# A change to a kernel

A Trainium2 kernel in raw Bass. Each change is traced through the code before it is run; then its result is given, and at the end why.

## The inputs

From the reference program:

~~~python
kernel_name = 'mk_gps_d1_gnn_r16_367c94'
~~~

The reference program's inputs, by name, type and shape:

~~~text
x: float32 [6250, 256]
src: int32 [100000]
dst: int32 [100000]
edge_weight: float32 [100000]
L0_gnn_W: float32 [256, 256]
L0_gnn_b: float32 [256]
L0_gnn_gamma: float32 [256]
L0_gnn_beta: float32 [256]
L0_mix_Wq: float32 [256, 256]
L0_mix_Wkv: float32 [512, 256]
L0_mix_Wproj: float32 [256, 256]
L0_mix_bproj: float32 [256]
L0_ffn_gate_w: float32 [256, 16]
L0_ffn_gate_b: float32 [16]
L0_ffn_w1: float32 [16, 256, 512]
L0_ffn_b1: float32 [16, 512]
L0_ffn_w2: float32 [16, 512, 256]
L0_ffn_b2: float32 [16, 256]
L0_ffn_gamma: float32 [256]
L0_ffn_beta: float32 [256]
~~~

## The kernel

This version passes the check below. Parts that the changes do not touch are left out, as marked.

~~~python
import math
from contextlib import ExitStack
import concourse.bass as bass
import numpy as np
from concourse import mybir
N = 6250
E = 100000
D = 256
P = 128
NT = 49
NP = NT * P
LASTN = N - 48 * P
# ... lines 13 to 65 left out
NH = 4
NEARLY = 8
# ... lines 68 to 73 left out
def plan():
# ... lines 75 to 78 left out
    steps = [Step() for _ in range(max(G, astep[-1] + 2))]
# ... lines 80 to 118 left out
    def wait_ge(self, name, value):
        if value > self.had.get(name, 0):
            self.had[name] = value
            self.eng.wait_ge(self.sems[name], value)
class Own:
    def __init__(self, on, name):
        self.on, self.name, self.n = on, name, 0
    def then(self, ins):
        self.n += 1
        ins.then_inc(self.on.sems[self.name], 1)
        return self.n
    def wait_ge(self, value):
        self.on.wait_ge(self.name, value)
def build(nc, A, out):
# ... lines 133 to 150 left out
    S = Sems()
# ... lines 152 to 186 left out
    ident = sb("ident", [P, P], f32)
# ... lines 188 to 196 left out
    ctk = sb("ctk", [P, 2, 132], f32)
    rows3 = sb("rows3", [P, 3, 256], f32)
    beta = sb("beta", [P, 256], f32)
    bankr = sb("bank", [98, 1040], bf16)
    bank = bankr[0:80, :]
    boffrow = bankr[96:98, 0:784].bitcast(i32)
    cbrow = bankr[96:97, 784:980].bitcast(i32).rearrange("a (t k) -> a t k", k=2)
    sel = sb("sel", [80, EXP], bf16)
    iota16 = sb("iota16", [P, EXP], u32)
    tailt = sb("tailt", [P, EXP], f32)
    head = sb("head", [P, EXP], f32)
    base0 = sb("base0", [P, EXP], f32)
    seen_tail = sb("seen_tail", [P, 2, EXP], f32)
    stat = sb("stat", [P, 6, NT], f32)
    dg = sb("dg", [P, 3, NT], f32)
    sdeg = sb("sdeg", [P, NT], f32)
    lastv = sb("lastv", [P, 4], f32)
    keep = sb("keep", [P, 2], f32)
    flag = sb("flag", [1, 4], i32)
    small = sb("small", [P, 2, 96], f32)
    isml = sb("isml", [P, 4, 64], f32)
    ismf = isml[:, :, :].rearrange("p a b -> p (a b)")
    pre, prei = ismf[:, 0:96], ismf[:, 96:128].bitcast(i32)
    imax = sb("imax", [P, 4, 8], u32)
    ioff = sb("ioff", [1, 4, 4], i32)
    pairs = sb("pairs", [P, 4, 32], f32)
    fullb = sb("fullb", [P, EXP], f32)
    bad16 = sb("bad16", [P, 1], f16)[:, :]
    cbt = sb("cbt", [NT, 2], f32)
    cbi = sb("cbi", [NT, 2], i32)[:, :]
    tailoff = sb("tailoff", [1, EXP], i32)
    gmax = sb("gmax", [P, 2, 8], f32)
    gidx = sb("gidx", [P, 2, 8], u32)
    gm = sb("gm", [P, 2, EXP], f16)
    gsel = sb("gsel", [P, 2, EXP], f32)
    slot = sb("slot", [P, NT, 2], i32)
    gate_w = sb("gate_w", [P, NT, 2], f32)
    empty2 = sb("empty2", [P, 2], f32)
    eps = sb("eps", [P, 1], f32)
    ones2 = sb("ones2", [2, 1], f32)
    join = sb("join", [1, 4], f32)
    pscr = sb("pscr", [1, 2], f32)
    zl16 = sb("zl16", [P, 16], f16)
    MISC = 6400
    misc = sb("misc", [P, MISC], f32)
    misc16 = misc[:, :].bitcast(f16)
    pos = [0]
    def cut(n):
# ... lines 245 to 251 stand in the diff
    ih = [cut(512).bitcast(f16)]
# ... lines 253 to 259 stand in the diff
    rowa = [cut(256) for _ in range(2)]
    assert pos[0] <= MISC, pos[0]
    izt.append(xr[0].bitcast(f16))
    ih.append(misc16[:, 2 * 768:2 * 768 + 1024])
    def hk(t):
        return rawslot[:, 15, 256 * t:256 * t + 256] if t < NEARLY else hkr[t % NH]
    agg = ctx.enter_context(nc.psum_tensor("agg", [P, 1536], f32))
    QT, IT, GB, OB, H = (ctx.enter_context(nc.psum_tensor(n, [P, 512], f32)) for n in ("QT", "IT", "GB", "OB", "H"))
    def ab(t):
        return agg[:, 512 * (t % 3):512 * (t % 3) + 512]
    ytab = dram("ytab", [2 * NP, 512], f16)
    xtd = dram("xtd", [P, NT * 256], f32)
    xsave = dram("xsave", [P, NT * 256], f32)
    disp = dram("disp", [DROWS, ROW], f32)
    ytok = dram("ytok", [DROWS, 256], i32)
    zpd = dram("zpd", [NP, 256], f32)
    zd = dram("zd", [NP, 256], f32)
    growd = dram("growd", [98, 8], i32)
    trowd = dram("trowd", [NT, 2], i32)
    x3 = A["x_pt"].rearrange("p (t c) -> p t c", c=256)
    rstd, nm, tA, tB = (stat[:, i, :] for i in range(4))
    mva = stat[:, 4:6, :].rearrange("p a b -> p (a b)").rearrange("p (t c) -> p t c", c=2)
    deg, dup, ddn = (dg[:, i, :] for i in range(3))
    dsti = ringf[:, 0:784].bitcast(i32)
    c0i = ringf[:, 784:1569].bitcast(i32)
    wf = ringf[:, 1570:2354]
    shr = ringf[:, 2354:3138].bitcast(i32)
    shr2 = ringf[:, 3138:3922].bitcast(i32)
    cmi = ringf[:, 3922:4706].bitcast(i32)
    d1 = ringf[:, 4706:5490]
    spot = at_ + 3 * CC + 2
    eqb = big16[:, 2 * spot:2 * spot + 896].rearrange("p (j w k) -> p j w k", w=8, k=4)
    fbn = small[:, :, :].rearrange("p a b -> p (a b)")[:, 72:96].rearrange("p (t c) -> p t c", c=6)
    bns = big[:, spot + 448:spot + 532].rearrange("p (a b c) -> p a b c", a=2, c=6)
    ohf = oh[:, :, :, :, :, :].rearrange("p a b c d e -> p (a b c d e)")
    arel, brel = ohf[:, 0:784], ohf[:, 784:1568]
    cmf = ohf[:, 1568:3136].bitcast(f32)
    cmp_ = ohf[:, 3136:3920]
    ybuf = [d1[:, 0:256], d1[:, 256:512]]
    a0b = big[:, spot + 532:spot + 630]
    sel8 = big[0:16, spot + 640:spot + 768]
    dmq = big[:, spot + 768:spot + 880]
    mask16 = big[:, spot + 880:spot + 896]
    sel32 = big[0:80, spot + 896:spot + 912]
    assert spot + 912 <= 32768 and 5490 <= 256 * R
    thr, rb0 = cbt[:, 0:1], cbt[:, 1:2]
# ... lines 306 to 506 left out
        sm, st = isml[:, 0, :], rawslot[:, 13, :]
# ... lines 508 to 512 left out
                def then(ins):
                    n[0] += 1
                    ins.then_inc(S["spare_dve"], 1)
                    e.wait_ge(S["spare_dve"], n[0])
# ... lines 517 to 535 left out
    def spare_act(e):
        f = settled(e)
        st = rawslot[:, 13, :]
        with e.If(f):
            spare_idle(e)
            for i in range(SPARE):
                e.wait_ge(S["spare_sp"], i * SLD + 48)
                for u in range(4):
                    hi_o, lo_o, raw = wparts(14, st, u)
                    e.activation(hi_o, raw, ACT.Copy, scale=16.0).then_inc(S["spare_act"], 1)
                e.wait_ge(S["spare_pe"], i * SPE + 1)
                e.activation(izt[0][:, 0:256], IT[:, 0:256], ACT.Copy).then_inc(S["spare_act"], 1)
# ... lines 548 to 550 left out
                e.activation(iy[0], OB[:, 0:256], ACT.Copy).then_inc(S["spare_act"], 1)
    def spare_pe(e):
# ... lines 553 to 556 left out
        with e.If(f):
            spare_idle(e)
            for i in range(SPARE):
# ... lines 560 to 562 left out
                for h in range(2):
                    m_ = e.transpose(IT[:, h * 128:h * 128 + 128], itrow[0][:, h * 128:h * 128 + 128], ident[:, :])
# ... lines 565 to 604 left out
    def final_sp(e, on):
# ... lines 606 to 619 left out
        on.wait_ge("k3", NT)
# ... lines 621 to 643 left out
    def final_dve(e, on, own):
        then = own.then
        on.wait_ge("ld_tok", 16 * 13)
        for p, ts in enumerate(PIECES):
# ... lines 648 to 671 left out
            x = then(e.scalar_tensor_tensor(tA[0:n, r], tB[0:n, r], -0.5, tB[0:n, r], ALU.mult, ALU.mult))
            own.wait_ge(x)
            x = then(e.scalar_tensor_tensor(tA[0:n, r], mva[0:n, r, 1], 1e-5, tA[0:n, r], ALU.add, ALU.mult))
            own.wait_ge(x)
            x = then(e.scalar_tensor_tensor(rstd[0:n, r], tA[0:n, r], 1.5, tB[0:n, r], ALU.add, ALU.mult))
# ... lines 677 to 681 left out
    def final_act(e, on):
        for p, ts in enumerate(PIECES):
            n, r = frows(ts[0]), slice(ts[0], ts[-1] + 1)
            on.wait_ge("fdve", ts[-1] + 1)
            e.activation(tA[0:n, r], mva[0:n, r, 1], ACT.Ln, bias=eps[0:n, :]).then_inc(S["fact"], 1)
            on.wait_ge("fact", 2 * p + 1)
            e.activation(tB[0:n, r], tA[0:n, r], ACT.Exp, scale=-0.5).then_inc(S["fact"], 1)
    GR = 98
    with ctx:
        blk = ctx.enter_context(nc.Block())
        @blk.sync
        def _(e):
            on = Waits(e, S)
            e.dma_start(dsti, A["dstT"]).then_inc(S["ld_dst"], 16)
            e.dma_start(prei[0:GR, 0:9], A["c0g"]).then_inc(S["ld_gr"], 16)
            e.dma_start(pre[0:GR, 0:24], A["grt"]).then_inc(S["ld_gr"], 16)
            e.dma_start(a0b, A["a0b"]).then_inc(S["ld_gr"], 16)
            e.dma_start(cbt[:, :], A["cbt"]).then_inc(S["ld_gr"], 16)
            e.dma_start(c0i, A["c0b"]).then_inc(S["ld_c0"], 16)
            e.dma_start(wf, A["wT"]).then_inc(S["ld_w"], 16)
            e.dma_start(iota[:, :, :], A["iota"]).then_inc(S["ld_iota"], 16)
            e.dma_start(ones16[:, :], A["ones16"]).then_inc(S["ld_iota"], 16)
            for i in range(7):
                e.dma_start(xa[:, 7 * i:7 * i + 7, 0:256], x3[:, 7 * i:7 * i + 7, :]).then_inc(S[f"ld_x{(0, 1, 2, 3, 3, 4, 4)[i]}"], 16)
                if i == 0:
                    e.dma_start(sel8, A["sel8"]).then_inc(S["ld_bank"], 16)
                    e.dma_start(mask16, A["mask16"]).then_inc(S["ld_bank"], 16)
                if i == 2:
                    e.dma_start(braw, A["biasraw"]).then_inc(S["ld_bank"], 16)
                    e.dma_start(sel32, A["sel"]).then_inc(S["ld_bank"], 16)
                    e.dma_start(rows3[:, :, :], A["rows3"]).then_inc(S["ld_bank"], 16)
            for o_, n in ((src[:, :], "srcT"), (ident[:, :], "ident"), (ident16[:, :], "ident16"), (iota_hi[:, :], "iotahi")):
                e.dma_start(o_, A[n]).then_inc(S["ld_ring"], 16)
            slow_deg_sp(e)
            e.dma_start(wkv, A["WkvT"]).then_inc(S["ld_ring"], 16)
            e.dma_start(bmask, A["bmask"]).then_inc(S["ld_ring"], 16)
            for i in range(7):
                on.wait_ge("lo_dve", sum(map(len, DVE_LO[:i + 1])))
                on.wait_ge("lo_pool", sum(map(len, POOL_LO[:i + 1])))
                e.dma_start(ytab[0:NP, :].rearrange("(t p) c -> p t c", p=P)[:, 7 * i:7 * i + 7, :],
                            yhl[:, 7 * i:7 * i + 7, :]).then_inc(S["st_y"], 16)
            on.wait_ge("dve_mid", 4)
            e.dma_start(growd[:, 0:8], prei[0:GR, 24:32]).then_inc(S["ld_row"], 16)
            e.dma_start(trowd, cbi).then_inc(S["ld_row"], 16)
            for o_, n in ((wpj[:, :, :], "WprojT"), (wq[:, :, :], "WqT"), (wg[:, :, :], "Wg"), (gw[:, :, :], "gw"),
                          (tri[:, :], "tri"), (iota16[:, :], "iota16"), (empty2[:, :], "empty2"), (tailt[:, :], "tail0"),
                          (head[:, :], "tail0"), (base0[:, :], "tail0"), (lastv[:, :], "lastv"), (beta[:, :], "beta")):
                e.dma_start(o_, A[n]).then_inc(S["ld_tok"], 16)
            on.wait_ge("ld_row", 32)
            e.dma_start(boffrow, growd.rearrange("(a g) k -> a (g k)", a=2)).then_inc(S["ld_row"], 16)
            e.dma_start(cbrow, trowd.unsqueeze(0)).then_inc(S["ld_row"], 16)
            slow_agg_sp(e)
            on.wait_ge("st_y", 16 * 7)
            on.wait_ge("flag", 1)
            half = e.value_load(flag[0:1, 1:2], min_val=0, max_val=NP)
            def self_rows(t):
                on.wait_ge("init", t - 1)
                e.dma_start(selfr[:, t % 2, :], ytab[bass.ds(half + t * P, P), :]).then_inc(S[f"selfr{t % 2}"], 16)
# ... lines 740 to 751 stand in the diff
                if n >= 7:
                    on.wait_ge("ctk", 1)
                if n == 14:
                    on.wait_ge("k3", NEARLY)
                for h, name in enumerate(("w1p", "w2p")):
                    on.wait_ge("wlo", 4 * (n - 1) + 2 * h + 2 if n < 15 else 4 * n)
                    e.dma_start(wraw(n, h), A[name][x]).then_inc(S[f"ld_wt{h}"], 16)
            def z_out(t):
                on.wait_ge("k4", t + 1)
                e.dma_start(zpd[t * P:t * P + P, :], rowa[t % 2][:, 0:256]).then_inc(S[f"st_z{t % 2}"], 16)
                on.wait_ge("kb", t + 1)
                e.dma_start(zd[t * P:t * P + P, :], zb[t % 2]).then_inc(S[f"st_z{t % 2}"], 16)
            def dispatched(t):
                on.wait_ge("fill", 16 * 2)
                on.wait_ge(f"sc0_{t % 2}", 16 * (t // 2 + 1))
                on.wait_ge(f"sc1_{t % 2}", 16 * (t // 2 + 1))
                if t:
                    on.wait_ge(f"sc0_{(t - 1) % 2}", 16 * ((t - 1) // 2 + 1))
                    on.wait_ge(f"sc1_{(t - 1) % 2}", 16 * ((t - 1) // 2 + 1))
            yregs = [e.alloc_register(name=f"ya{i}") for i in range(8)]
            def block(k):
                return e.snap(yregs[k % 8], min_val=0, max_val=DROWS - P)
            def item_rows(k):
                on.wait_ge("itp", k - 2)
                if k < ND:
                    dispatched(SEEN[k // 2])
                    on.wait_ge("wlo", 4 * EXP)
                    on.wait_ge("pick", k // 2 + 1)
                    e.reg_load(yregs[k % 8:k % 8 + 1], ioff[0:1, k // 2 % 4, k % 2:k % 2 + 1])
                else:
                    on.wait_ge("left", 1)
                    e.reg_load(yregs[k % 8:k % 8 + 1], tailoff[0:1, k - ND:k - ND + 1])
                e.dma_start(itrow[k % 3], disp[bass.ds(block(k), P), :]).then_inc(S[f"it{k % 3}"], 16)
            def item_store(k):
                on.wait_ge("iout", k + 1)
                if k >= ND:
                    for j in range(2):
                        on.wait_ge(f"sm{j}", 16 * len(range(j, ND, 2)))
                e.dma_start(ytok[bass.ds(block(k), P), :], iy[k % 2].bitcast(i32)).then_inc(S[f"sm{k % 2}"], 16)
            self_rows(0)
            self_rows(1)
            selfs = 2
            for t in range(CTX0):
                xt_out(t)
            e.dma_start(disp[0:EXP * CAP, :].rearrange("(x p) c -> x p c", p=CAP)[:, 0:P, :],
                        A["zrows"][0:EXP * P, :].rearrange("(x p) c -> x p c", p=P)).then_inc(S["fill"], 16)
            e.dma_start(disp[EMPTY:EMPTY + 2 * P, :], A["zrows"][0:2 * P, :]).then_inc(S["fill"], 16)
            for i, s in enumerate(STEPS):
# ... lines 800 to 807 stand in the diff
                for k in STEPS[i - 2].item if i >= 2 else []:
                    item_store(k)
# ... lines 810 to 817 stand in the diff
                    weights(STEPS[i + 1].w)
            for k in STEPS[-2].item:
                item_store(k)
            loaded = TAILK[0]
            for k in STEPS[-1].item:
                item_store(k)
            for k in TAILK:
                while loaded < min(k + 6, NI):
                    item_rows(loaded)
                    loaded += 1
                item_store(k)
            spare_sp(e)
            final_sp(e, on)
        @blk.gpsimd
        def _(e):
            on = Waits(e, S)
            own = Own(on, "own_pool")
            for o_, v in ((pscr[:, :], 0.0), (eps[:, :], 1e-5), (zl16[:, :], 0.0), (ones2[:, :], 1.0), (xa[:, :, 256:257], 1.0),
                          (sdeg[:, :], 1.0), (bank[:, :], 0.0)):
                e.memset(o_, v).then_inc(S["pre"], 1)
            on.wait_ge("ld_gr", 64)
            c0g, lo8, hi8 = pre[0:GR, 32:41], pre[0:GR, 0:8], pre[0:GR, 8:16]
            n0 = own.then(e.tensor_copy(c0g, prei[0:GR, 0:9]))
            own.wait_ge(n0)
            n1 = own.then(e.tensor_tensor(pre[0:GR, 41:49], c0g[:, 0:8], lo8, ALU.subtract))
            n2 = own.then(e.tensor_tensor(pre[0:GR, 49:57], hi8, c0g[:, 0:8], ALU.subtract))
            on.wait_ge("dve_pre", 2)
            n4 = own.then(e.tensor_copy(pre[0:GR, 57:66], prei[0:GR, 16:25]))
            own.wait_ge(n4)
            b9 = pre[0:GR, 66:75]
            n5 = own.then(e.tensor_tensor(b9, c0g, pre[0:GR, 57:66], ALU.subtract))
            own.wait_ge(n5)
            n6 = own.then(e.tensor_tensor(pre[0:GR, 75:83], b9[:, 0:8], b9[:, 1:9], ALU.subtract))
            own.wait_ge(n6)
            e.tensor_scalar(pre[0:GR, 57:65], pre[0:GR, 75:83], 128.0, 0.0, ALU.add, ALU.add).then_inc(S["pool_pre"], 1)
            on.wait_ge("act_pre", 1)
            e.tensor_tensor(sw16[:, 1, :], wf, sw16[:, 0, :], ALU.subtract).then_inc(S["pool_pre"], 1)
            on.wait_ge("act_pre", 4)
            m1 = own.then(e.tensor_tensor(d1, dstf, c0f[:, 0:CC], ALU.subtract))
            e.tensor_tensor(d2, c0f[:, 1:CC + 1], dstf, ALU.subtract).then_inc(S["pool_pre"], 1)
            on.wait_ge("act_pre", 5)
            own.wait_ge(m1)
            e.tensor_tensor(loc[:, :], d1, cmf, ALU.add).then_inc(S["pool_pre"], 1)
            on.wait_ge("pool_pre", 4)
            n = 0
# ... lines 863 to 889 left out
            def dispatch(t):
# ... lines 891 to 893 left out
                for j in range(2):
                    e.indirect_dma_start(disp, bass.IndirectOffsetOnAxis(ap=slot[:, t, j:j + 1], axis=0), rowa[t % 2],
                                         None).then_inc(S[f"sc{j}_{t % 2}"], 16)
# ... lines 897 to 907 left out
        def _(e):
# ... lines 909 to 912 left out
            e.activation(sw16[:, 0, :], wf, ACT.Copy).then_inc(S["act_pre"], 1)
            on.wait_ge("dve_pre", 1)
            e.activation(brel, shr2, ACT.Copy).then_inc(S["act_pre"], 1)
            on.wait_ge("ld_dst", 16)
            e.activation(dstf, dsti, ACT.Copy).then_inc(S["act_pre"], 1)
            on.wait_ge("ld_c0", 16)
            e.activation(c0f, c0i, ACT.Copy).then_inc(S["act_pre"], 1)
            on.wait_ge("dve_pre", 3)
            e.activation(cmf, cmi, ACT.Copy).then_inc(S["act_pre"], 1)
            on.wait_ge("pre", 7)
            def ln_root(i):
                r = slice(7 * i, 7 * i + 7)
                on.wait_ge("ln_var", i + 1)
                a_ = own.then(e.activation(tA[:, r], mva[:, r, 1], ACT.Ln, bias=eps[:, :]))
                own.wait_ge(a_)
                e.activation(tB[:, r], tA[:, r], ACT.Exp, scale=-0.5).then_inc(S["ln_y"], 1)
            def xn_tiles(i):
                on.wait_ge("ln_rstd", i + 1)
                for t in range(7 * i, 7 * i + 7):
                    e.activation(xa[:, t, 0:256], xa[:, t, 0:256], ACT.Identity, bias=nm[:, t:t + 1],
                                 scale=rstd[:, t:t + 1]).then_inc(S["xn"], 1)
            def deg_out(pc):
                on.wait_ge("degmm", PIECE_G[pc] + 1)
                e.activation(dms[pc], agg[0:16, 512 * (pc % 2):512 * (pc % 2) + 112], ACT.Copy).then_inc(S["dms"], 1)
            def deg_root(pc):
# ... lines 938 to 941 left out
                e.activation(ddn[:, r], dup[:, r], ACT.Exp, scale=-0.5).then_inc(S["dinv0"], 1)
            def y_hi(i):
                on.wait_ge("dup", i + 1)
                on.wait_ge("xn", 7 * i + 7)
                for t in range(7 * i, 7 * i + 7):
                    e.activation(yhl[:, t, 0:256], xa[:, t, 0:256], ACT.Copy, scale=dup[:, t:t + 1]).then_inc(S["y_hi"], 1)
            for i in range(7):
# ... lines 949 to 956 left out
                if i == 1:
                    on.wait_ge("ld_bank", 16 * 5)
                    n = [own.then(e.activation(braw[:, a_:b_], braw[:, a_:b_], ACT.Copy, scale=f_))
                         for a_, b_, f_ in ((0, 512, 16.0), (512, 768, 256.0))]
                    e.activation(sel[:, :], sel32, ACT.Copy).then_inc(S["bank"], 1)
                    e.activation(rows3[:, 1:3, :], rows3[:, 1:3, :], ACT.Copy, scale=0.5).then_inc(S["bank"], 1)
                    own.wait_ge(n[1])
                    e.activation(bp, braw, ACT.Copy).then_inc(S["bank"], 1)
                    on.wait_ge("bank", 3)
                    e.activation(bank[0:16, :], bp[0:16, :], ACT.Copy).then_inc(S["bank"], 1)
                if i == 4:
                    on.wait_ge("bank_pool", 1)
                    e.activation(bq, braw, ACT.Copy).then_inc(S["bank"], 1)
                    on.wait_ge("bank", 5)
                    e.activation(bank[32:48, :], bq[32:48, :], ACT.Copy).then_inc(S["bank"], 1)
                if i == 6:
                    on.wait_ge("bank_pool", 2)
                    e.activation(bank[64:80, :], braw[64:80, :], ACT.Copy).then_inc(S["bank"], 1)
            deg_out(6)
            deg_root(6)
            y_hi(6)
            def xt_evict(t):
                on.wait_ge("xtp", t + 1)
                if t >= 4:
                    on.wait_ge(f"sto{t % 4}", 16 * (t // 4))
                    on.wait_ge("ctxk", t - 3)
                e.activation(xts[t % 4], H[:, 0:256], ACT.Copy).then_inc(S["xts"], 1)
            def k_parts(t):
                kv = (GB, OB)[t % 2]
                on.wait_ge("ctxk", t + 1)
                on.wait_ge("k2", t - 1)
                on.wait_ge("dve_mid", 1)
                e.activation(ke[t % 2], kv[:, 0:256], ACT.Exp).then_inc(S["kparts"], 1)
                e.activation(kr[t % 2], kv[:, 0:256], ACT.Relu).then_inc(S["kparts"], 1)
            def ctx_tile(t):
                if t + 1 < NT:
                    xt_evict(t + 1)
                k_parts(t)
            def context():
                on.wait_ge("ctxs", NT)
                for h in range(2):
                    e.activation(ssb[h], (QT, IT)[h][:, 0:257], ACT.Copy).then_inc(S["sev"], 1)
                for ch in range(2):
                    on.wait_ge("ctxf", ch + 1)
                    e.activation(stb[ch], (GB, OB)[ch][:, 0:256], ACT.Copy).then_inc(S["sev"], 1)
            def gs_evict(t):
# ... lines 1003 to 1009 stand in the diff
                e.activation(gst, ab(t)[:, 256:512], ACT.Copy).then_inc(S["gst"], 1)
            def root(name, t, sm, n):
                on.wait_ge(name + "v", t + 1)
                a_ = own.then(e.activation(sm[:, n + 8:n + 9], sm[:, n + 7:n + 8], ACT.Ln, bias=eps[:, :]))
                own.wait_ge(a_)
                e.activation(sm[:, n + 9:n + 10], sm[:, n + 8:n + 9], ACT.Exp, scale=-0.5).then_inc(S[name + "y"], 1)
            def q_parts(t):
                on.wait_ge("q", t + 1)
                on.wait_ge("proj", t)
                e.activation(eb, QT[:, 0:256], ACT.Exp).then_inc(S["qe"], 1)
                on.wait_ge("abt", t)
                e.activation(rb, QT[:, 0:256], ACT.Relu).then_inc(S["qe"], 1)
            def at_evict(t):
# ... lines 1023 to 1032 stand in the diff
                e.activation(ztb, GB[:, 256:512], ACT.Copy).then_inc(S["zt"], 1)
            def gate_exp(t):
                on.wait_ge("df", t + 1)
                sm = small[:, t % 2, :]
                e.activation(sm[:, 49:50], sm[:, 48:49], ACT.Exp).then_inc(S["ex"], 1)
            def item_in(k, j):
                on.wait_ge("itp", k + 1)
                on.wait_ge("il1", k if j < 1 else k - 1)
                bank_ = (IT[:, :], agg[:, 0:512])[max(j, 0) % 2]
                if j >= 1:
                    on.wait_ge("k3", NT)
                e.activation(izt[max(j, 0) % 2][:, 0:256], bank_[:, 0:256], ACT.Copy).then_inc(S["ih0"], 1)
            def item_relu(k, j):
                on.wait_ge("il1", k + 1)
                on.wait_ge("il2", k if j < 1 else k - 1)
                if j >= 1:
                    on.wait_ge("gn", NT)
                    on.wait_ge("k3", NT)
                bank_ = (H[:, :], agg[:, 512:1024])[max(j, 0) % 2]
                e.activation(ih[max(j, 0) % 2][:, 0:512], bank_, ACT.Relu).then_inc(S["irelu"], 1)
            def item_out(k, j):
                on.wait_ge("il2", k + 1)
                if k >= 2:
                    on.wait_ge(f"sm{k % 2}", 16 * (k // 2))
                bank_ = (OB[:, :], agg[:, 1024:1536])[max(j, 0) % 2]
                e.activation(iy[k % 2], bank_[:, 0:256], ACT.Copy).then_inc(S["iout"], 1)
            def weights(n):
                x = WORDER[n]
                for u in range(4):
                    on.wait_ge(f"ld_wt{u // 2}", 16 * (n + 1))
                    if n >= 14:
                        on.wait_ge("wlo", 4 * n)
                    hi_o, _, raw = wparts(x, wstage(n), u)
                    e.activation(hi_o, raw, ACT.Copy, scale=16.0).then_inc(S["whi"], 1)
            on.wait_ge("flag", 1)
            on.wait_ge("y_hi", NT)
            xt_evict(0)
            for t in range(CTX0):
                ctx_tile(t)
            last = None
            for i, s in enumerate(STEPS):
                if s.item:
                    item_in(s.item[0], -1)
                for t in s.E:
                    gs_evict(t)
                if last is not None:
# ... lines 1079 to 1126 left out
        def _(e):
# ... lines 1128 to 1160 left out
            def ln_stats(i):
                on.wait_ge(f"ld_x{(0, 1, 2, 3, 3, 4, 4)[i]}", 32 if i > 2 else 16)
# ... lines 1163 to 1171 left out
            def ln_rstd(i):
                r = slice(7 * i, 7 * i + 7)
                on.wait_ge("ln_y", i + 1)
                a_ = then(e.scalar_tensor_tensor(tA[:, r], tB[:, r], -0.5, tB[:, r], ALU.mult, ALU.mult))
                own.wait_ge(a_)
                a_ = then(e.scalar_tensor_tensor(tA[:, r], mva[:, r, 1], 1e-5, tA[:, r], ALU.add, ALU.mult))
                own.wait_ge(a_)
                a_ = then(e.scalar_tensor_tensor(rstd[:, r], tA[:, r], 1.5, tB[:, r], ALU.add, ALU.mult))
# ... lines 1180 to 1249 left out
            a_ = then(e.tensor_scalar(tA[:, :], rstd, 0.5, None, ALU.mult))
            on.wait_ge("ln_rstd", 7)
            e.tensor_scalar(tB[:, :], nm, 0.5, None, ALU.mult).then_inc(S["dve_mid"], 1)
# ... lines 1253 to 1307 left out
                a_ = then(e.tensor_tensor(xoh[:, 0, :], iota_hi[:, :], loc[:, bass.ds(cb, 1)].to_broadcast([P, P]), ALU.is_equal))
                own.wait_ge(a_)
                for j in range(2):
                    e.tensor_tensor(xoh[:, 1 + j, :], xoh[:, 0, :], whl[:, j, bass.ds(cb, 1)].to_broadcast([P, P]),
                                    ALU.mult).then_inc(S["xoh"], 1)
            def k_sum(t):
                on.wait_ge("kparts", 2 * (t + 1))
                on.wait_ge("ctxs", t - 1)
                e.scalar_tensor_tensor(kb[t % 2], ke[t % 2], 1.0, kr[t % 2], ALU.min, ALU.add).then_inc(S["k2"], 1)
            def context():
                on.wait_ge("ctxf", 3)
                on.wait_ge("sev", 2)
                on.wait_ge("ld_ring", 16 * 6)
                for h in range(2):
                    then(e.tensor_tensor(ctk[:, h, 0:128], H[:, h * 128:h * 128 + 128], bmask, ALU.mult))
                    ins = e.tensor_scalar(ctk[:, h, 128:132], bmask.rearrange("p (a b) -> p a b", b=32)[:, :, 0],
                                          ssb[h][:, 256:257], None, ALU.mult)
                    if h == 0:
                        then(ins)
                    else:
                        own.wait_ge(own.n)
                        ins.then_inc(S["ctk"], 1)
            def gnn_row(t):
                on.wait_ge("gn", t + 1)
                on.wait_ge("bank", 2)
                e.scalar_tensor_tensor(hk(t), ab(t)[:, 0:256], ddn[:, t:t + 1], rows3[:, 0, :],
                                       ALU.mult, ALU.add).then_inc(S["hk"], 1)
            def stats(v, sm, n, name, k=None):
                if k is not None:
                    own.wait_ge(k)
                a_ = then(e.bn_stats(sm[:, n:n + 6], v))
                own.wait_ge(a_)
                e.bn_aggr(sm[:, n + 6:n + 8], sm[:, n:n + 6]).then_inc(S[name + "v"], 1)
            def root(t, sm, n, name):
                v_, x_, y_, r_ = (sm[:, n + 7 + i:n + 8 + i] for i in range(4))
                on.wait_ge(name + "v", t + 1)
                on.wait_ge(name + "y", t + 1)
                a_ = then(e.scalar_tensor_tensor(x_, v_, 1e-5, y_, ALU.add, ALU.mult))
                own.wait_ge(a_)
                a_ = then(e.scalar_tensor_tensor(x_, x_, -0.5, y_, ALU.mult, ALU.mult))
                own.wait_ge(a_)
                a_ = then(e.scalar_tensor_tensor(r_, x_, 1.5, y_, ALU.add, ALU.mult))
                own.wait_ge(a_)
            def gnn_tile(t):
                sm, h, b = small[:, t % 2, :], hk(t), t % 2
# ... lines 1353 to 1359 stand in the diff
                e.scalar_tensor_tensor(zb[b], h, 0.0, xr[b], ALU.max, ALU.add).then_inc(S["k3"], 1)
                on.wait_ge("k3", t + 1)
            def q_sum(t):
                on.wait_ge("qe", 2 * (t + 1))
                e.scalar_tensor_tensor(eb, eb, 1.0, rb, ALU.min, ALU.add).then_inc(S["qk"], 1)
            def att_scale(t):
                sm = small[:, t % 2, :]
                at2 = QT[:, 0:264].rearrange("p (h c) -> p h c", h=2)
                on.wait_ge("att", t + 1)
                a_ = then(e.tensor_scalar(sm[:, 32:40].rearrange("p (h c) -> p h c", h=2), at2[:, :, 128:132], 1e-6, None, ALU.max))
                own.wait_ge(a_)
                a_ = then(e.reciprocal(sm[:, 40:48], sm[:, 32:40]))
                own.wait_ge(a_)
                e.tensor_tensor(rb.rearrange("p (h a c) -> p h a c", h=2, a=4),
                                at2[:, :, 0:128].rearrange("p h (a c) -> p h a c", a=4),
                                sm[:, 40:48].rearrange("p (h a) -> p h a", h=2).unsqueeze(3).to_broadcast([P, 2, 4, 32]),
# ... lines 1376 to 1382 stand in the diff
                own.wait_ge(own.n)
            def z_rows(t):
                sm, b = small[:, t % 2, :], t % 2
                root(t, sm, 16, "z")
                if t >= 2:
                    for j in range(2):
                        on.wait_ge(f"sc{j}_{b}", 16 * (t // 2))
                    on.wait_ge(f"st_z{b}", 32 * (t // 2))
                e.tensor_scalar(rowa[b][:, 0:256], zb[b], sm[:, 22:23], sm[:, 26:27], ALU.subtract, ALU.mult).then_inc(S["k4"], 1)
            def z_beta(t):
                on.wait_ge("ld_tok", 16 * 12)
                on.wait_ge("k4", t + 1)
                e.tensor_tensor(zb[t % 2], zb[t % 2], beta[:, :], ALU.add).then_inc(S["kb"], 1)
            def gate_top(t):
                sm, b = small[:, t % 2, :], t % 2
                on.wait_ge("gate", t + 1)
                m_ = then(e.max(gmax[:, b, :], GB[:, 0:EXP]))
                own.wait_ge(m_)
                i_ = then(e.max_index(gidx[:, b, :], gmax[:, b, :], GB[:, 0:EXP]))
                e.tensor_tensor(sm[:, 48:49], gmax[:, b, 1:2], gmax[:, b, 0:1], ALU.subtract).then_inc(S["df"], 1)
                own.wait_ge(i_)
                on.wait_ge("cnt", t)
                args = (gm[:, :, :], iota16[:, :].unsqueeze(1).to_broadcast([P, 2, EXP]),
                        gidx[:, b, 0:2].unsqueeze(2).to_broadcast([P, 2, EXP]), ALU.is_equal)
                if t == NT - 1:
                    a_ = then(e.tensor_tensor(*args))
                    own.wait_ge(a_)
                    e.tensor_scalar(gm[:, :, :], gm[:, :, :], lastv[:, 0:1], None, ALU.mult).then_inc(S["mk"], 1)
                else:
                    e.tensor_tensor(*args).then_inc(S["mk"], 1)
            def gate_slots(t):
                sm, b = small[:, t % 2, :], t % 2
                on.wait_ge("cnt", t + 1)
                on.wait_ge("mk", t + 1)
                if t:
                    own.wait_ge(hold["tail"])
                p_ = then(e.tensor_tensor(sm[:, 56:72], GB[:, 16:32], tailt[:, :], ALU.add))
                on.wait_ge("ex", t + 1)
                s0 = then(e.tensor_scalar(sm[:, 50:51], sm[:, 49:50], 256.0, 256.0, ALU.mult, ALU.add))
                own.wait_ge(p_)
                r_ = then(e.tensor_tensor(gsel[:, :, :], gm[:, :, :], sm[:, 56:72].unsqueeze(1).to_broadcast([P, 2, EXP]), ALU.mult))
                hold["tail"] = then(e.tensor_tensor(tailt[:, :], GB[:, 32:48], tailt[:, :], ALU.add))
                own.wait_ge(s0)
                s1 = then(e.reciprocal(gate_w[:, t, 0:1], sm[:, 50:51]))
                own.wait_ge(r_)
# ... lines 1428 to 1501 left out
            for i, s in enumerate(STEPS):
# ... lines 1503 to 1511 left out
                if s.A is not None:
                    stats(hk(s.A), small[:, s.A % 2, :], 0, "h")
# ... lines 1514 to 1583 left out
        def _(e):
# ... lines 1585 to 1623 left out
            def x_flip(t):
# ... lines 1625 to 1627 left out
                for h in range(2):
                    m_ = e.transpose(H[:, h * 128:h * 128 + 128], xa[:, t, h * 128:h * 128 + 128], ident[:, :])
# ... lines 1630 to 1638 left out
            def key_sums(t):
                n = LASTN if t == NT - 1 else P
                on.wait_ge("k2", t + 1)
# ... lines 1642 to 1653 left out
            def context():
                for ch in range(2):
                    on.wait_ge("sev", 2)
                    on.wait_ge("kparts", 2 * NT)
                    for h in range(2):
                        m_ = e.transpose((GB, OB)[ch][:, h * 128:h * 128 + 128], ssb[h][:, ch * 128:ch * 128 + 128], ident[:, :])
# ... lines 1660 to 1667 left out
            bregs = [[e.alloc_register(name=f"bk{i}_{j}") for j in range(8)] for i in range(2)]
# ... lines 1669 to 1672 left out
                    on.wait_ge("ld_row", 64)
                n = min(8, C - 8 * g)
                e.reg_load(bregs[g % 2][:n], boffrow[g // 49:g // 49 + 1, 8 * (g % 49):8 * (g % 49) + n])
            def init(t):
                on.wait_ge(f"selfr{t % 2}", 16 * (t // 2 + 1))
                if t >= 3:
                    on.wait_ge("hk", t - 2)
                else:
                    on.wait_ge("deg", 7)
                    on.wait_ge("dms", 7)
                for j in range(2):
                    m_ = e.matmul(ab(t)[:, 0:256], ident16[:, :], selfr[:, t % 2, 256 * j:256 * j + 256], start=j == 0, stop=False,
                                  skip_group_check=True)
                m_.then_inc(S["init"], 1)
            def extra(t):
                on.wait_ge("xoh", 2 * t)
                e.reg_load([xreg], cbrow[0:1, t, 1:2])
                a_ = e.snap(xreg, min_val=0, max_val=(R - 1) * 512)
                hi = ring[:, bass.ds(a_, 256)]
                lo = ring[:, bass.ds(a_ + 256, 256)]
                o_ = ab(t)[:, 0:256]
                e.matmul(o_, xoh[:, 1, :], hi, start=False, stop=True, skip_group_check=True)
                e.matmul(o_, xoh[:, 1, :], lo, start=False, stop=True, skip_group_check=True)
                return e.matmul(o_, xoh[:, 2, :], hi, start=False, stop=True, skip_group_check=True)
            def quad(q):
                g = q // 2
                on.wait_ge("oh", 2 * (g + 1))
                for t in range(NT):
                    if INIT_Q[t] == q:
                        init(t)
                ex = [t for t in range(1, NT) if EXTRA_Q[t] == q]
                cs = list(range(4 * q, min(4 * q + 4, C)))
                for c in cs:
                    on.wait_ge(f"in{c // 4 % RQ}", 64 * (c // R) + 16 * min(4, C - c // 4 * 4))
                    b_ = e.snap(bregs[g % 2][c % 8], min_val=0, max_val=1024)
                    o_ = agg[:, bass.ds(b_, 256)]
                    e.lower_ap(o_)
                    a_ = (c % R) * 512
                    for yp, wp in ((0, 0), (1, 0), (0, 1)):
                        m_ = e.matmul(o_, oh[:, g % 2, wp, (c % 8) // 4, :, c % 4], ring[:, a_ + 256 * yp:a_ + 256 * yp + 256],
                                      start=False, stop=True, skip_group_check=True)
                for t in ex:
                    m_ = extra(t)
                m_.then_inc(S["agg"], 1)
            def e_flip(t):
# ... lines 1718 to 1724 stand in the diff
                for h in range(2):
# ... lines 1726 to 1734 stand in the diff
                        m_ = e.matmul(QT[:, o_ * 128:o_ * 128 + 128], wq[:, h, o_ * 128:o_ * 128 + 128],
                                      xt[b][:, h * 128:h * 128 + 128], start=h == 0, stop=h == 1)
                m_.then_inc(S["q"], 1)
            def attend(t):
                on.wait_ge("qk", t + 1)
                for o_ in range(2):
                    m_ = e.matmul(QT[:, o_ * 132:o_ * 132 + 132], eb[:, o_ * 128:o_ * 128 + 128], ctk[:, o_, :], start=True, stop=True)
                m_.then_inc(S["att"], 1)
            def att_flip(t):
                on.wait_ge("av", t + 1)
                for h in range(2):
                    m_ = e.transpose(QT[:, h * 128:h * 128 + 128], rb[:, h * 128:h * 128 + 128], ident[:, :])
                m_.then_inc(S["abt"], 1)
            def project(t):
                on.wait_ge("at", t + 1)
                on.wait_ge("bank", 7)
                e.matmul(QT[:, 256:512], sel[:, 0:1].to_broadcast([80, P]), bank[:, 768:1024], start=True, stop=False)
                for o_ in range(2):
                    m_ = e.matmul(QT[:, 256:512], eb[:, o_ * 128:o_ * 128 + 128], wpj[:, o_, :], start=False, stop=o_ == 1)
                m_.then_inc(S["proj"], 1)
            def z_flip(t):
                on.wait_ge("k4", t + 1)
                on.wait_ge("slot", t)
                for h in range(2):
                    m_ = e.transpose(GB[:, 256 + h * 128:384 + h * 128], rowa[t % 2][:, h * 128:h * 128 + 128], ident[:, :])
                m_.then_inc(S["ztp"], 1)
            def gate(t):
                on.wait_ge("zt", t + 1)
                for h in range(2):
                    e.matmul(GB[:, 0:EXP], ztb[:, h * 128:h * 128 + 128], gw[:, h, :], start=h == 0, stop=False)
                e.matmul(GB[:, 0:EXP], sel[:, 0:1].to_broadcast([80, P]), bank[:, 1024:1040], start=False,
                         stop=True).then_inc(S["gate"], 1)
            def places(t):
                on.wait_ge("mk", t + 1)
                for j in range(2):
                    e.matmul(GB[:, 16:32], tri[:, :], gm[:, j, :], start=j == 0, stop=j == 1)
                for j in range(2):
                    m_ = e.matmul(GB[:, 32:48], ones16[:, :], gm[:, j, :], start=j == 0, stop=j == 1)
                m_.then_inc(S["cnt"], 1)
            def item_flip(k, j):
                on.wait_ge(f"it{k % 3}", 16 * (k // 3 + 1))
                on.wait_ge("izl", k if j < 1 else k - 1)
                if j == 1:
                    on.wait_ge("hk", NT)
                bank_ = (IT[:, :], agg[:, 0:512])[max(j, 0) % 2]
                for h in range(2):
                    m_ = e.transpose(bank_[:, h * 128:h * 128 + 128], itrow[k % 3][:, h * 128:h * 128 + 128], ident[:, :])
# ... lines 1782 to 1888 left out
def pack(inputs):
# ... lines 1890 to 1924 left out
    a["rows3"] = np.broadcast_to(np.stack([g["L0_gnn_b"], g["L0_gnn_gamma"], g["L0_gnn_beta"]]), (P, 3, 256))
    a["gam"] = np.broadcast_to(g["L0_ffn_gamma"], (P, 256))
    a["beta"] = np.broadcast_to(g["L0_ffn_beta"], (P, 256))
    a["ident"] = np.eye(P, dtype=f4)
# ... lines 1929 to 1964 left out
~~~

## The check

Each version is built for the chip and then run in the instruction-level simulator with its race detector on. The run must end, and the outputs must be finite and agree with the reference within bounds. A version can fail by a data race, a semaphore race, a deadlock, NaN or inf, wrong values, a read of memory that it has not written, or a refusal by the build. The simulator fills memory that was never written with NaN and refuses most reads of bytes that still belong to an earlier tile.

## Change 1, to the kernel above

~~~diff
--- before.py
+++ after.py
@@ -245,7 +245,7 @@
         pos[0] += n
         return misc[:, pos[0] - n:pos[0]]
     hkr = [cut(256) for _ in range(NH)]
-    gs, gst = cut(256), cut(256)
+    gst = cut(256)
     tok0 = pos[0]
     itrow = [cut(256) for _ in range(3)]
     izt = [cut(256).bitcast(f16)]
@@ -253,7 +253,7 @@
     iy = [cut(256) for _ in range(2)]
     rawx = misc[:, tok0:tok0 + 2048]
     assert pos[0] - tok0 >= 2048
-    xr, xt = [cut(256) for _ in range(2)], [cut(256) for _ in range(2)]
+    xr, xt = [cut(256) for _ in range(2)], [cut(256) for _ in range(3)]
     eb, rb = cut(256), cut(256)
     ztb = cut(256)
     zb = [cut(256) for _ in range(2)]
@@ -740,12 +740,17 @@
             def xt_out(t):
                 on.wait_ge("xts", t + 1)
                 e.dma_start(xtd[:, t * 256:t * 256 + 256], xts[t % 4]).then_inc(S[f"sto{t % 4}"], 16)
-            def att_rows(t):
+            def q_rows(t):
                 on.wait_ge("ctk", 1)
                 for i in range(4):
                     on.wait_ge(f"sto{i}", 16 * len(range(i, NT, 4)))
-                on.wait_ge("k3", t - 1)
-                e.dma_start(xt[t % 2], xtd[:, t * 256:t * 256 + 256]).then_inc(S[f"lx{t % 2}"], 16)
+                if t >= 3:
+                    on.wait_ge("k3", t - 2)
+                e.dma_start(xt[t % 3], xtd[:, t * 256:t * 256 + 256]).then_inc(S[f"ld_x{t % 3}"], 16)
+            def x_rows(t):
+                on.wait_ge("ctk", 1)
+                if t >= 2:
+                    on.wait_ge("k3", t - 1)
                 e.dma_start(xr[t % 2], A["x_pt"][:, t * 256:t * 256 + 256]).then_inc(S[f"lx{t % 2}"], 16)
             def weights(n):
                 x = WORDER[n]
@@ -800,8 +805,10 @@
                 for t in s.ctx:
                     xt_out(t)
                 if i == CTX_STEPS - 1:
-                    att_rows(0)
-                    att_rows(1)
+                    for t in range(3):
+                        q_rows(t)
+                    for t in range(2):
+                        x_rows(t)
                 while selfs < NT and s.g is not None and INIT_Q[selfs - 1] // 2 <= s.g:
                     self_rows(selfs)
                     selfs += 1
@@ -810,8 +817,11 @@
                 if i + 1 < len(STEPS):
                     for k in STEPS[i + 1].item:
                         item_rows(k)
-                if s.A is not None and s.A + 2 < NT:
-                    att_rows(s.A + 2)
+                if s.A is not None:
+                    if s.A + 2 < NT:
+                        x_rows(s.A + 2)
+                    if s.A + 3 < NT:
+                        q_rows(s.A + 3)
                 if s.B is not None:
                     z_out(s.B)
                 if i + 1 < len(STEPS) and STEPS[i + 1].w is not None:
@@ -1003,7 +1013,9 @@
                 on.wait_ge("agg", END_Q[t] + 1)
                 on.wait_ge("etp", t)
                 on.wait_ge("bank", 7)
-                e.activation(gs, ab(t)[:, 0:256], ACT.Copy).then_inc(S["gs"], 1)
+                if t >= NEARLY:
+                    on.wait_ge("k3", t - 3 if t >= NEARLY + NH else NEARLY)
+                e.activation(hk(t), ab(t)[:, 0:256], ACT.Copy).then_inc(S["gs"], 1)
             def gst_evict(t):
                 on.wait_ge("etp", t + 1)
                 on.wait_ge("gn", t)
@@ -1023,10 +1035,10 @@
                 on.wait_ge("abt", t + 1)
                 e.activation(eb, QT[:, 0:256], ACT.Copy).then_inc(S["at"], 1)
             def x_half(t):
-                on.wait_ge(f"lx{t % 2}", 32 * (t // 2 + 1))
+                on.wait_ge(f"lx{t % 2}", 16 * (t // 2 + 1))
                 on.wait_ge("q", t + 1)
                 on.wait_ge("dve_mid", 2)
-                e.activation(xt[t % 2], xr[t % 2], ACT.Identity, bias=tB[:, t:t + 1], scale=tA[:, t:t + 1]).then_inc(S["xh"], 1)
+                e.activation(xt[t % 3], xr[t % 2], ACT.Identity, bias=tB[:, t:t + 1], scale=tA[:, t:t + 1]).then_inc(S["xh"], 1)
             def zt_evict(t):
                 on.wait_ge("ztp", t + 1)
                 on.wait_ge("gate", t)
@@ -1353,7 +1365,7 @@
                 root(t, sm, 0, "h")
                 k1 = then(e.scalar_tensor_tensor(h, h, sm[:, 6:7], rows3[:, 1, :], ALU.subtract, ALU.mult))
                 own.wait_ge(k1)
-                k2 = then(e.scalar_tensor_tensor(h, h, sm[:, 10:11], xt[b], ALU.mult, ALU.add))
+                k2 = then(e.scalar_tensor_tensor(h, h, sm[:, 10:11], xt[t % 3], ALU.mult, ALU.add))
                 own.wait_ge(k2)
                 if t >= 2:
                     on.wait_ge(f"st_z{b}", 32 * (t // 2))
@@ -1376,7 +1388,7 @@
                                 ALU.mult).then_inc(S["av"], 1)
             def x_parts(t):
                 on.wait_ge("xh", t + 1)
-                then(e.tensor_tensor(xt[t % 2], xt[t % 2], rows3[:, 2, :], ALU.add))
+                then(e.tensor_tensor(xt[t % 3], xt[t % 3], rows3[:, 2, :], ALU.add))
                 on.wait_ge("proj", t + 1)
                 e.tensor_tensor(xr[t % 2], xr[t % 2], QT[:, 256:512], ALU.add).then_inc(S["zx"], 1)
                 on.wait_ge("zx", t + 1)
@@ -1718,7 +1730,7 @@
                 on.wait_ge("gs", t + 1)
                 on.wait_ge("ld_tok", 16 * 12)
                 for h in range(2):
-                    m_ = e.transpose(ab(t)[:, 256 + h * 128:384 + h * 128], gs[:, h * 128:h * 128 + 128], ident[:, :])
+                    m_ = e.transpose(ab(t)[:, 256 + h * 128:384 + h * 128], hk(t)[:, h * 128:h * 128 + 128], ident[:, :])
                 m_.then_inc(S["etp"], 1)
             def e_gnn(t):
                 on.wait_ge("gst", t + 1)
@@ -1726,9 +1738,9 @@
                     m_ = e.matmul(ab(t)[:, 0:256], gst[:, h * 128:h * 128 + 128], wg[:, h, :], start=h == 0, stop=h == 1)
                 m_.then_inc(S["gn"], 1)
             def queries(t):
-                b = t % 2
+                b = t % 3
                 on.wait_ge("ctk", 1)
-                on.wait_ge(f"lx{b}", 32 * (t // 2 + 1))
+                on.wait_ge(f"ld_x{b}", 16 * (t // 3 + 2))
                 on.wait_ge("zx", t)
                 for o_ in range(2):
                     for h in range(2):
~~~

### Trace

**Step 1. The hunks in order.**
- Layout 1: `gs` disappears and `gst` moves down one 256-word cut in `misc`.
- Layout 2: `xt` grows from two to three slots. `xr` and `tok0` shift down by 256.
- SP: `att_rows` splits into `q_rows` (`xt[t % 3]`, `ld_x{t % 3}`) and `x_rows` (`xr[t % 2]`, `lx{t % 2}`).
- SP prologue: three `q_rows`, two `x_rows`. SP loop: `x_rows(s.A + 2)`, `q_rows(s.A + 3)`.
- ACT `gs_evict`: the target becomes `hk(t)`, with a new wait on `k3`.
- ACT `x_half`: the `lx` target becomes 16 per load, output `xt[t % 3]`.
- DVE `gnn_tile` and `x_parts`: index `t % 3`.
- PE `e_flip` reads `hk(t)`. `queries` uses `t % 3` and waits on `ld_x{b}`.

**Step 2. Space in `misc`.** `hkr` takes 0..1024, `gst` 1024..1280, so `tok0` = 1280. `itrow` 768, `izt` 256, `ih` 512 and `iy` 512 give 2048, so the first assert holds at 3328. `xr` ends at 3840, `xt` at 4608, `eb`/`rb` at 5120, `ztb` at 5376, `zb` at 5888, `rowa` at 6400. `assert pos[0] <= MISC` holds exactly at 6400.

**Step 3. The hard-coded alias.** `ih.append(misc16[:, 2 * 768:2 * 768 + 1024])` is words 768..1280. These were `hkr[3]` and `gs`; now they are `hkr[3]` and `gst`. Does `item_relu` with j = 1 overwrite a live `gst`? It waits `gn` >= NT and `k3` >= NT. `gn` 49 comes from the last `e_gnn` matmul, the last reader of `gst`. `k3` 49 covers `hkr[3]`. The alias stays safe. `izt[1]` is taken from `xr[0]` by name, so it follows the shift, and `item_in` with j >= 1 waits `k3` NT.

**Step 4. Reused semaphores `ld_x0..2`.** The start-up loop gives tags (0, 1, 2, 3, 3, 4, 4), so `ld_x0`, `ld_x1` and `ld_x2` each reach 16 once. `queries(t)` waits 16 * (t // 3 + 2): t = 0, 1, 2 wait 32; t = 3 waits 48; t = 48 waits 288 on `ld_x0`, which receives 1 + 17 loads = 288. Counts agree.

Could a later load satisfy an early wait? `ln_stats` waits 16 long before `ctk`, and `q_rows` waits `ctk` first. Could two DMAs in flight share one semaphore? The Trainium skill's DMA page warns that two in flight on one semaphore can fill each other's counts. `q_rows(3)` waits `k3` >= 1, and `gnn_tile(0)` lies behind `x_half(0)`, which waits `q` 1, so the first load's full count was already seen. For t = 20, `k3` >= 18 means tile 17, the previous user of slot 2, is finished. No overlap.

**Step 5. `xt` hazards.** Slot t % 3 is read by `queries(t)`, overwritten by `x_half(t)` after `q` t+1, updated by `x_parts` after `xh` t+1, and read by `gnn_tile(t)` as `xt[t % 3]` before `k3`. The refill waits `k3` >= (t + 3) - 2 = t + 1, past that read. All five index sites use `t % 3`.

The DRAM source `xtd` needs every `xt_out` landed. The four `sto` waits remain in `q_rows`, called before any `x_rows` in the prologue.

**Step 6. `xr` hazards.** `x_rows(t)` waits `k3` >= t - 1, so tile t - 2 has read `xr[b]` into `zb[b]`. One load per tile on `lx` gives 16 * (t // 2 + 1): t = 0 and 1 wait 16, t = 48 waits 400 = 25 loads. `x_half` reads only after that, and `x_parts` writes `xr` after `xh`. The chain is complete.

**Step 7. SP order.** At step A the SP queue issues `x_rows(A + 2)`, then `q_rows(A + 3)`; both need `k3` >= A + 1. The removed `att_rows(A + 2)` also needed `k3` >= A + 1, so SP blocks no longer than before. With A = 46, `x_rows(48)` runs and `q_rows(49)` is skipped; A = 45 issues `q_rows(48)`. No tile lacks a load.

**Step 8. `hk(t)` as the staging row.** ACT writes `hk(t)` and raises `gs`; `e_flip` reads it after `gs` t+1 and raises `etp`; `gst_evict` waits `etp`, `e_gnn` waits `gst`, `gnn_row` waits `gn` t+1 and only then overwrites `hk(t)`. Reader and writer are ordered. `init(t + 3)` still waits `hk` t + 1, so the agg bank is not reused early.

**Step 9. Reuse of `hkr` by ACT.** Formerly only DVE wrote `hk(t)` rows into these slots, in its own program order. Now t = 12 waits `k3` >= 9, so tile 8, the previous owner of `hkr[0]`, is finished. t = 48 waits 45, covering tile 44. The slot reuse is exact.

**Step 10. Early tiles in `rawslot[:, 15]`.** Does the earlier write hit start-up scratch in the same storage? `gs_evict(0)` waits `agg` and `bank` 7. `agg` follows `init(0)`, which waits `selfr0`, `deg` 7 and `dms` 7; the self row is issued after `st_y` 112. So the degree work, y rows and bank building are finished. The definition of `rawslot` is left out, so full disjointness cannot be shown. The later weight load `weights(14)` waits `k3` NEARLY.

**Step 11. Can the new `k3` wait lock?** Tiles 8..11 wait `k3` >= 8, that is `gnn_tile(7)`. That tile needs ACT's `root("h", 7)` and `x_half(7)`. On ACT, `gs_evict` stands at the head of its step. If tile 8 sat in `s.E` of a step no later than the one with A = 7, ACT would block itself. For t >= 12 the wait is on tile t - 4, which DVE order already had to finish before `gnn_row(t)`, though ACT's place for that root is not printed.

Placement of E and A is made in `plan()`, whose lines are left out. With about 16 chunks a tile, E advances about one tile in two steps while A may go one a step, so A can have caught up by tile 8; a long context phase would prevent that. This stays open.

**Step 12. Operand legality.** ACT copying PSUM f32 to SBUF f32, and PE transposing an SBUF f32 row with `ident`, keep the same shapes [P, 256] and [P, 128]. Nothing new for the build.

**Step 13. Weighing.** Buffers, counts and aliases close. The riskiest new access is ACT's write of `hk(t)` into a slot that DVE reads, closed by `on.wait_ge("k3", t - 3 if t >= NEARLY + NH else NEARLY)`. The one remaining fault candidate is that same line for tiles 8..11, a deadlock if the hidden plan puts E(8) before tile 7 is finished. The printed lines show no such placement, so the forecast is a pass, with deadlock second.

Verdict before the run: it passes the check (chance of passing: 66 in 100).

### Result

The version deadlocked.

~~~text
DeadlockException: Deadlock detected!
simulate(): machine quiescent with 40 timeline(s) still parked — deadlock:
  core 0 I-12344: parked on SemWait { wait: SyncWait { sync_type: semaphore, id: 234, ant_name: Some("k_gate"), wait_mode: sem_ge_imm, wait_value: Some(3), wait_reg: None }, receive_overhead_ns: 7 }
  core 0 I-23675: parked on SemWait { wait: SyncWait { sync_type: semaphore, id: 213, ant_name: Some("k_gs"), wait_mode: sem_ge_imm, wait_value: Some(9), wait_reg: None }, receive_overhead_ns: 29 }
[cut]
~~~

## Trying a fix

Step 11 found it: `k_gs` parked at 9 is `e_flip(8)`, so `gs_evict(8)` likely waits for `k3` 8, while `k_gate` 3 holds DVE at `gate_top(2)`. Tiles 8..11 are the first owners of `hkr[0..3]`; only later tiles need that wait. The message is cut.

~~~diff
--- before.py
+++ after.py
@@ -1014,6 +1014,6 @@
                 on.wait_ge("etp", t)
                 on.wait_ge("bank", 7)
-                if t >= NEARLY:
-                    on.wait_ge("k3", t - 3 if t >= NEARLY + NH else NEARLY)
+                if t >= NEARLY + NH:
+                    on.wait_ge("k3", t - NH + 1)
                 e.activation(hk(t), ab(t)[:, 0:256], ACT.Copy).then_inc(S["gs"], 1)
             def gst_evict(t):
~~~

Tiles 8..11 no longer wait for tile 7, whose storage in `rawslot` they do not touch. Tile 12 still waits for `k3` 9, and tile 48 for 45, so every reused slot keeps its guard. Two risks remain: the hidden plan could place tile t - 4 in the same step as E(t), which would lock again, or a left-out line could use `hkr` as earlier scratch. Both look unlikely. Chance of passing: 83 in 100.

The patched version passed the check.

The run confirms that the narrowed wait removes the deadlock; the patched version was not run on a chip. The patch cures the fault and gives up no part of the change: tiles 12 and later keep their `k3` guard. That no left-out line uses `hkr` earlier, and how far E leads A, were guesses at left-out lines; the run met no fault there. The change's other hunks were not tested alone.

## Why change 1 failed

The rule comes from the code: a wait must not need work queued behind its own dependants. The Trainium skill's debugging page lists unsatisfiable semaphore waits as a cause of hangs. Before the change, ACT copied into the separate `gs` with no `k3` wait, and DVE alone wrote `hk(t)`, in its own program order. A chip would hang too (not run).

The trace in hindsight. Step 11 reached the right line and left it open with "A can have caught up by tile 8", an assumed pace. Step 13 then counted the unseen plan in favour of a pass.

Step 9 is correct for t = 12 and t = 48 but never asked what the wait protects for tiles 8 to 11. `hk(t)` answers: those tiles open fresh slots, so the wait guards no earlier `hk` row. The patched version drops it there and passes.

The same function gives eight early rows plus a ring of `NH = 4`, twelve in all. Such storage suggests an E stage that runs several tiles ahead of `gnn_tile`. The new wait demands that tile 7 be finished before tile 8 is even evicted, a lead of nothing. This was a reason to expect a cycle before the run, though only the message shows the lag, with DVE still at tile 2's gate: `gate_top(2)` needs PE's `gate(2)`, while PE stands at `e_flip(8)`, which needs `gs_evict(8)`. ACT's own park at `k3` 8 is not in the printed part of the message, so that link is inferred; the pass with only the wait of tiles 8 to 11 dropped bears it out. The counts of 288 on `ld_x0` and of 45 on `k3` for t = 48 stand on recount.

To carry over. When a producer is given a wait before it writes a rotated buffer, check for each index range which earlier owner the wait protects. Compare the lead it still permits with the lead for which the buffers were sized.
